# A change to a kernel

A Trainium2 kernel in Tile for eight cores. Each change is traced through the code before it is run; then its result is given, and at the end why.

## The inputs

From the reference program:

~~~python
kernel_name = 'mk_adj_resnorm_d2_adj_r2_7d6f2f'
~~~

The reference program's inputs, by name, type and shape, before any split over the cores:

~~~text
x: bfloat16 [2048, 512]
adj: bfloat16 [2048, 2048]
L0_gnn_W_seq: bfloat16 [512, 512]
L0_gnn_a1: bfloat16 [32]
L0_gnn_a2: bfloat16 [32]
L0_gnn_W_out: bfloat16 [512, 512]
L0_gnn_b_out: bfloat16 [512]
L1_gnn_W: bfloat16 [8, 512, 64]
L1_gnn_a1: bfloat16 [8, 64]
L1_gnn_a2: bfloat16 [8, 64]
L1_gnn_W1: bfloat16 [256, 512]
L1_gnn_b1: bfloat16 [256]
L1_gnn_W2: bfloat16 [128, 256]
L1_gnn_b2: bfloat16 [128]
L1_gnn_W3: bfloat16 [256, 128]
L1_gnn_b3: bfloat16 [256]
L1_gnn_W4: bfloat16 [512, 256]
L1_gnn_b4: bfloat16 [512]
~~~

## The kernel

This version passes the check below.

~~~python
import contextlib
import concourse.bass as bass
import concourse.tile as tile
from concourse import mybir
from concourse.masks import make_identity
from concourse.kernels.custom_comms.mesh import tile_mesh_alltoall_device
from concourse.kernels.custom_comms.subchip_allgather import get_dma_mask_from_physical
from concourse.libnrt import PhysicalAddress
from concourse.replica_groups import logical_to_physical_core_id
BF = mybir.dt.bfloat16
F32 = mybir.dt.float32
A = mybir.AluOpType
AF = mybir.ActivationFunctionType
COMPUTE = {
    mybir.EngineType.PE, mybir.EngineType.DVE, mybir.EngineType.Activation, mybir.EngineType.Pool,
}
GROUPS = [list(range(8))]
N = 2048
D = 512
NT = N // 128
CLAMP = 40.0
EPS = 1e-5
PLAN0 = (
    "D0 A2 D5 D1 D8 P0 xS0 M1 xS1 D3 E1 xS2 M5 xS3 M8 E5 A6 P2 E0 M3 E8 A10 D4 E3 M6 A12 "
    "D13 E6 P10 D9 E2 M13 A7 M12 E13 M9 A14 E12 P4 E10 M7 E9 A15 M14 E7 D16 E14 A20 D11 D17 P16 E4 "
    "M11 A23 M20 E11 M17 A21 E20 D19 P15 E17 E16 D25 A18 M21 M19 E21 A26 M18 E19 P23 E15 M25 E18 A29 M26 E25 "
    "D22 A24 E26 xV D28 P29 E23 M22 A27 xW M24 E22 M28 E24 xY A30 M27 E28 E29 D31 E27 M30 M31 E30 E31 "
)
PLAN1 = (
    "A1 D2 D6 M2 A0 P1 M6 E2 D11 A8 E6 D9 M11 A3 M8 E11 P0 E1 M9 A4 E8 D7 E9 D14 A5 D10 "
    "M4 P3 E0 A12 M14 E4 M5 E14 A13 M12 E5 P7 M10 E3 E12 M13 E10 D15 E13 M15 E7 E15 "
)
def input_shard_spec():
    return {"x": (("core_a", "core_b", "hbm"), None)}
def kernel(tc, ins, outs):
    nc = tc.nc
    out = outs[0]
    with (
        tc.sbuf_pool(name="const", bufs=1) as cp,
        tc.sbuf_pool(name="work", bufs=1) as wp,
        tc.sbuf_pool(name="ring", bufs=4) as rp,
        tc.psum_pool(name="acc", bufs=1) as ap_,
        tc.psum_pool(name="ps", bufs=4) as pp,
    ):
        ident = cp.tile([128, 128], BF, name="ident")
        x_sb = cp.tile([128, 2, D], BF, name="x_sb")
        w0 = cp.tile([128, 4, D], BF, name="w0")
        wo = cp.tile([128, 4, D], BF, name="wo")
        w1g = cp.tile([128, 4, 8, 64], BF, name="w1g")
        m1t = cp.tile([128, 4, 256], BF, name="m1t")
        m2t = cp.tile([128, 2, 128], BF, name="m2t")
        m3t = cp.tile([128, 1, 256], BF, name="m3t")
        m4t = cp.tile([128, 2, 512], BF, name="m4t")
        adjT = cp.tile([128, NT, N], BF, name="adjT")
        av1 = cp.tile([128, 2, 4], BF, name="av1")
        bo = cp.tile([1, D], BF, name="bo")
        b4 = cp.tile([1, D], BF, name="b4")
        b123 = cp.tile([128, 5], BF, name="b123")
        bias = cp.tile([128, 5], F32, name="bias")
        ones = cp.tile([1, 128], BF, name="ones")
        col1 = cp.tile([128, 1], BF, name="col1")
        wz = cp.tile([128, 512], BF, name="wz")
        nc.vector.memset(wz[:], 0.0)
        make_identity(nc, ident[:])
        nc.vector.memset(ones[:], 1.0)
        nc.vector.memset(col1[:], 1.0)
        def warm(n, after=None):
            src = wz[:] if after is None else after
            t = pp.tile([128, 512], F32, name="warm", tag="warm", bufs=1)
            for _ in range(n):
                nc.tensor.matmul(t[:], lhsT=wz[:, 0:128], rhs=src, start=True, stop=True, skip_group_check=True)
        warm(12)
        arow = cp.tile([1, 2, 32], BF, name="arow")
        for i, nm in enumerate(("L0_gnn_a1", "L0_gnn_a2")):
            nc.scalar.dma_start(arow[:, i, :], ins[nm][:].unsqueeze(0))
        nc.scalar.preload_act_table_set("natural_log_exp_and_others")
        def adj_load(j0, j1):
            nc.sync.dma_start_transpose(adjT[:, j0:j1, :], ins["adj"][:, j0 * 128 : j1 * 128])
        def late_loads():
            for kt in range(4):
                nc.sync.dma_start(
                    w1g[:, kt], ins["L1_gnn_W"][:, kt * 128 : kt * 128 + 128, :].rearrange("h p d -> p h d")
                )
            with nc.allow_non_contiguous_dma(reason="small vectors"):
                for i, nm in enumerate(("L1_gnn_a1", "L1_gnn_a2")):
                    nc.sync.dma_start(av1[:, i], ins[nm][:, :].flatten().rearrange("(q p) -> p q", p=128))
                nc.sync.dma_start(b123[:, 0:2], ins["L1_gnn_b1"][:].rearrange("(m p) -> p m", p=128))
                nc.sync.dma_start(b123[:, 2:3], ins["L1_gnn_b2"][:].unsqueeze(1))
                nc.sync.dma_start(b123[:, 3:5], ins["L1_gnn_b3"][:].rearrange("(m p) -> p m", p=128))
            nc.sync.dma_start(wo[:], ins["L0_gnn_W_out"][:, :].rearrange("(k p) f -> p k f", p=128))
            nc.sync.dma_start(bo[:], ins["L0_gnn_b_out"][:].unsqueeze(0))
            nc.sync.dma_start(b4[:], ins["L1_gnn_b4"][:].unsqueeze(0))
        ab0 = cp.tile([128, 4, 32], BF, name="ab0")
        ab1 = cp.tile([128, 4, 16], BF, name="ab1")
        sel = cp.tile([128, 2, 128], BF, name="sel")
        epsc = cp.tile([128, 1], F32, name="epsc")
        nc.vector.memset(sel[:], 0.0)
        for i in range(2):
            for g in range(4):
                o = (g // 2) * 4 + 2 * i + g % 2
                nc.vector.memset(sel[32 * g : 32 * g + 32, i, o : o + 121 : 40], 1.0)
        nc.vector.memset(ab1[:], 0.0)
        nc.vector.memset(epsc[:], EPS)
        f1 = ab1[:].rearrange("p a b -> p (a b)")
        def early_vectors(arow):
            arep = cp.tile([1, 2, 4, 32], BF, name="arep")
            nc.vector.tensor_copy(arep[:], arow[:].unsqueeze(2).to_broadcast([1, 2, 4, 32]))
            ac = pp.tile([128, 2], F32, name="ac", tag="ps")
            for i in range(2):
                nc.tensor.matmul(
                    ac[:, i : i + 1], lhsT=arep[:, i].rearrange("p a b -> p (a b)"), rhs=ones[:, 0:1],
                    start=True, stop=True,
                )
            acs = cp.tile([128, 2], F32, name="acs")
            nc.vector.tensor_copy(acs[:], ac[:])
            t0 = cp.tile([128, 128], BF, name="abt")
            nc.vector.tensor_scalar(t0[:], sel[:, 0, :], acs[:, 0:1], None, A.mult)
            nc.vector.scalar_tensor_tensor(
                ab0[:].rearrange("p a b -> p (a b)"), sel[:, 1, :], acs[:, 1:2], t0[:], A.mult, A.add
            )
        def late_vectors():
            nc.vector.tensor_copy(bias[:], b123[:])
            for i in range(2):
                for g in range(2):
                    o = 2 * g + i
                    nc.vector.tensor_copy(f1[64 * g : 64 * g + 64, o : o + 61 : 20], av1[64 * g : 64 * g + 64, i, :])
        def transpose_weight(w, name):
            wT = wp.tile([128, 4, D], BF, name=name + "T", tag="wT")
            for q in range(4):
                t = pp.tile([128, 4, 128], BF, name="tp", tag="ps")
                for kt in range(4):
                    nc.tensor.transpose(t[:, kt, :], w[:, kt, q * 128 : q * 128 + 128], ident[:])
                cpy = nc.vector.tensor_copy if q % 2 == 0 else nc.scalar.copy
                cpy(wT[:, q, :], t[:].rearrange("p a b -> p (a b)"))
            return wT
        def fold_sums(wT, ab, ncol):
            ps = pp.tile([128, 4, ncol], F32, name="fold", tag="ps")
            for kt in range(4):
                for q in range(4):
                    nc.tensor.matmul(
                        ps[:, kt, :], lhsT=wT[:, q, kt * 128 : kt * 128 + 128], rhs=ab[:, q, :],
                        start=(q == 0), stop=(q == 3),
                    )
            return ps
        def fold_copy(ps, ncol, name):
            wa = cp.tile([128, 4, ncol], BF, name=name + "A")
            nc.vector.tensor_copy(wa[:], ps[:])
            return wa
        def fold(wT, ab, ncol, name):
            return fold_copy(fold_sums(wT, ab, ncol), ncol, name)
        def transpose_rows(src, name, evac=None):
            dst = wp.tile([128, 4, 2, 128], BF, name=name, tag="tr", bufs=2)
            for rb in range(2):
                t = pp.tile([128, 4, 128], BF, name="tp", tag="ps")
                for k in range(4):
                    nc.tensor.transpose(t[:, k, :], src(rb, k), ident[:])
                if evac is not None:
                    evac(dst[:, :, rb, :], t[:])
                elif rb == 0:
                    nc.vector.tensor_copy(dst[:, :, rb, :], t[:])
                else:
                    nc.scalar.copy(dst[:, :, rb, :], t[:])
            return dst
        def project(xT, w, get_wa, nh, name):
            width = 32 + 2 * nh
            snd = wp.tile([128, 8, 2, width], F32, name=name + "snd", tag="snd")
            rcv = cp.tile([128, 8, 2, width], F32, name=name + "rcv")
            sb = snd[:].rearrange("p s b w -> p (s b w)").bitcast(BF).rearrange("p (s b w) -> p s b w", s=8, b=2)
            wa = None
            for rb in range(2):
                ps = pp.tile([128, D], F32, name="proj", tag="ps")
                for k in range(4):
                    nc.tensor.matmul(ps[:], lhsT=xT[:, k, rb, :], rhs=w[:, k, :], start=(k == 0), stop=(k == 3))
                v = ps[:].rearrange("p (s c) -> p s c", s=8)
                if rb == 0:
                    nc.vector.tensor_copy(sb[:, :, rb, 0:64], v)
                    wa = get_wa()
                else:
                    nc.scalar.copy(sb[:, :, rb, 0:64], v)
            ss = pp.tile([128, 2, 8, 2 * nh], F32, name="score", tag="ps")
            for rb in range(2):
                for k in range(4):
                    nc.tensor.matmul(ss[:, rb], lhsT=xT[:, k, rb, :], rhs=wa[:, k, :], start=(k == 0), stop=(k == 3))
            nc.vector.tensor_copy(snd[:, :, :, 32:].rearrange("p s b w -> p b s w"), ss[:])
            tile_mesh_alltoall_device(
                tc,
                rcv[:].rearrange("p r b w -> p r (b w)"),
                snd[:].rearrange("p r b w -> p r (b w)"),
                replica_groups=GROUPS,
            )
            return rcv, sb
        def out_of_range(s2, nh, name):
            mx = wp.tile([128, 2], F32, name=name + "mx")
            bad = wp.tile([128, 1], BF, name=name + "bad")
            cnt = wp.tile([1, 1], mybir.dt.int32, name=name + "cnt")
            s2v = s2.rearrange("p j h -> p h j")
            nc.vector.tensor_reduce(mx[:, 0:1], s2v, mybir.AxisListType.XY, A.max)
            nc.vector.tensor_reduce(mx[:, 1:2], s2v, mybir.AxisListType.XY, A.min)
            nc.vector.tensor_scalar(mx[:, 1:2], mx[:, 1:2], -1.0, mx[:, 0:1], A.mult, A.max)
            nc.vector.tensor_scalar(bad[:], mx[:, 0:1], mx[:, 1:2], CLAMP, A.max, A.is_gt)
            t = pp.tile([1, 1], F32, name="cnt", tag="ps")
            nc.tensor.matmul(t[:], lhsT=bad[:], rhs=col1[:], start=True, stop=True)
            nc.vector.tensor_copy(cnt[:], t[:])
            return nc.values_load(cnt[:], min_val=0, max_val=128)
        def attend_true_max(rcv, nh, dh, layer, hid, name):
            r32 = rcv[:].rearrange("p r b w -> p (r b) w")
            rbf = rcv[:].rearrange("p r b w -> p (r b w)").bitcast(BF).rearrange("p (j w) -> p j w", j=NT)
            s1 = r32[:, :, 32 : 32 + nh]
            s2 = r32[:, :, 32 + nh : 32 + 2 * nh]
            big = 65500.0 if layer == 0 else 9e15
            at = (lambda h: bass.ds(h, 1)) if nh > 1 else (lambda h: slice(0, 1))
            parts = [wp.tile([128, NT], BF, name=name + "sp%d" % i) for i in range(3)]
            rest = wp.tile([128, NT], F32, name=name + "rest")
            s1h = wp.tile([128, NT], F32, name=name + "s1h")
            seq = wp.tile([128, NT, dh], BF, name=name + "seq")
            with tc.For_i(0, nh, 1) if nh > 1 else contextlib.nullcontext(0) as h:
                nc.vector.tensor_copy(rest[:].unsqueeze(2), s2[:, :, at(h)])
                nc.vector.tensor_copy(s1h[:].unsqueeze(2), s1[:, :, at(h)])
                nc.vector.tensor_copy(
                    seq[:], rbf[:, :, bass.ds(h * dh, dh)] if nh > 1 else rbf[:, :, 0:dh]
                )
                for i in range(3):
                    nc.vector.tensor_copy(parts[i][:], rest[:])
                    if i < 2:
                        nc.vector.tensor_tensor(rest[:], rest[:], parts[i][:], A.subtract)
                S2 = [rp.tile([128, 1024], F32, name="S2" + name, tag="ep", bufs=3) for _ in range(2)]
                for c in range(4):
                    ub = pp.tile([128, 512], F32, name="ub", tag="ps")
                    for j in range(4):
                        for i in range(3):
                            nc.tensor.matmul(
                                ub[:, j * 128 : j * 128 + 128],
                                lhsT=parts[i][:, 4 * c + j : 4 * c + j + 1].to_broadcast([128, 128]),
                                rhs=ident[:], start=(i == 0), stop=(i == 2),
                            )
                    nc.vector.tensor_copy(S2[c // 2][:, c % 2 * 512 : c % 2 * 512 + 512], ub[:])
                with tc.For_i(0, NT, 1) as it:
                    an = rp.tile([128, N], BF, name="t" + name, tag="e", bufs=8)
                    nc.sync.dma_start(an[:], ins["adj"][bass.ds(it * 128, 128), :])
                    m = wp.tile([128, 7], F32, name="fm", tag="fm")
                    nc.vector.tensor_copy(m[:, 6:7], s1h[:, bass.ds(it, 1)])
                    es = []
                    for c in range(2):
                        e = rp.tile([128, 1024], F32, name="t" + name, tag="e", bufs=8)
                        f = rp.tile([128, 1024], F32, name="t" + name, tag="e", bufs=8)
                        ac = an[:, c * 1024 : c * 1024 + 1024]
                        nc.vector.tensor_scalar(f[:], S2[c][:], m[:, 6:7], None, A.add)
                        nc.vector.scalar_tensor_tensor(e[:], f[:], 0.2, f[:], A.mult, A.max)
                        if layer:
                            nc.vector.tensor_scalar(f[:], ac, 0.0, None, A.is_gt)
                            nc.vector.tensor_scalar(f[:], f[:], big, -big, A.mult, A.add)
                        else:
                            nc.vector.tensor_scalar(f[:], ac, big, -big, A.mult, A.add)
                        nc.vector.tensor_tensor(e[:], e[:], f[:], A.add)
                        nc.vector.tensor_reduce(m[:, c : c + 1], e[:], mybir.AxisListType.X, A.max)
                        es.append(e)
                    nc.vector.tensor_scalar(m[:, 0:1], m[:, 0:1], m[:, 1:2], -1.0, A.max, A.mult)
                    p = rp.tile([128, N], BF, name="e" + name, tag="e", bufs=8)
                    for c in range(2):
                        nc.scalar.activation(
                            p[:, c * 1024 : c * 1024 + 1024], es[c][:], AF.Exp, bias=m[:, 0:1], accum_out=m[:, 2 + c : 3 + c]
                        )
                    nc.vector.tensor_tensor(m[:, 4:5], m[:, 2:3], m[:, 3:4], A.add)
                    nc.vector.reciprocal(m[:, 5:6], m[:, 4:5])
                    pT = rp.tile([128, NT, 128], BF, name="e" + name, tag="ep", bufs=3)
                    for q in range(4):
                        t = pp.tile([128, 4, 128], BF, name="tp", tag="ps")
                        for k in range(4):
                            jt = 4 * q + k
                            nc.tensor.transpose(t[:, k, :], p[:, jt * 128 : jt * 128 + 128], ident[:])
                        nc.vector.tensor_copy(pT[:, 4 * q : 4 * q + 4, :], t[:])
                    o = pp.tile([128, dh], F32, name="fo", tag="ps")
                    for jt in range(NT):
                        nc.tensor.matmul(
                            o[:], lhsT=pT[:, jt, :], rhs=seq[:, jt, :], start=(jt == 0), stop=(jt == NT - 1)
                        )
                    nc.vector.tensor_scalar(hid[:, bass.ds(it, 1), at(h), :], o[:].unsqueeze(1).unsqueeze(1), m[:, 5:6], None, A.mult)
        def attend(rcv, nh, dh, plan, hid, hr, name, nwarm, hooks=None, closing=None):
            r32 = rcv[:].rearrange("p r b w -> p (r b) w")
            rbf = rcv[:].rearrange("p r b w -> p (r b w)").bitcast(BF).rearrange("p (j w) -> p j w", j=NT)
            s1 = r32[:, :, 32 : 32 + nh]
            s2 = r32[:, :, 32 + nh : 32 + 2 * nh]
            s12c = wp.tile([128, NT, 2 * nh], F32, name=name + "s12c")
            ucol = wp.tile([128, NT, nh], BF, name=name + "ucol")
            wcol = wp.tile([128, NT, nh], F32, name=name + "wcol")
            nwcol = wp.tile([128, NT, nh], F32, name=name + "nwcol")
            es2 = wp.tile([128, NT, nh], F32, name=name + "es2")
            el2 = wp.tile([128, NT, nh], F32, name=name + "el2")
            V = wp.tile([128, NT, nh, dh + 1], BF, name=name + "V", tag="V")
            L = wp.tile([128, NT, nh, dh + 1], BF, name=name + "L", tag="L")
            U = [wp.tile([128, N], BF, name=name + "U%d" % h, tag="U%d" % h) for h in range(nh)]
            s12 = r32[:, :, 32 : 32 + 2 * nh]
            nc.vector.tensor_scalar(s12c[:], s12, CLAMP, -CLAMP, A.min, A.max)
            s1c, s2c = s12c[:, :, 0:nh], s12c[:, :, nh : 2 * nh]
            nc.scalar.activation(ucol[:], s1c, AF.Exp, scale=0.8)
            nc.scalar.activation(wcol[:], s2c, AF.Exp, scale=-0.8)
            nc.vector.tensor_scalar(nwcol[:], wcol[:], -1.0, None, A.mult)
            nc.scalar.activation(es2[:], s2c, AF.Exp)
            nc.scalar.activation(el2[:], s2c, AF.Exp, scale=0.2)
            thirds = ((0, 8, nc.vector.tensor_copy), (8, 12, nc.scalar.copy), (12, 16, nc.vector.tensor_copy))
            halves = ((0, 8, nc.vector.tensor_copy), (8, 16, nc.scalar.copy))
            for h in range(nh):
                for j0, j1, cpy in halves if h else thirds:
                    ub = pp.tile([128, (j1 - j0) * 128], BF, name="ub", tag="ps")
                    for j in range(j0, j1):
                        nc.tensor.transpose(
                            ub[:, (j - j0) * 128 : (j - j0) * 128 + 128],
                            ucol[:, j, h : h + 1].to_broadcast([128, 128]), ident[:],
                        )
                    cpy(U[h][:, j0 * 128 : j1 * 128], ub[:])
            for dst, f in ((V, es2), (L, el2)):
                nc.gpsimd.tensor_tensor(
                    dst[:, :, :, 0:dh], rbf[:, :, 0:64].rearrange("p j (h d) -> p j h d", h=nh),
                    f[:].unsqueeze(3).to_broadcast([128, NT, nh, dh]), A.mult,
                )
                nc.gpsimd.tensor_copy(dst[:, :, :, dh : dh + 1], f[:].unsqueeze(3))
            far = out_of_range(s2, nh, name)
            acc = ap_.tile([128, 3, 512], F32, name="acc", tag="acc")
            cell = nh * (dh + 1)
            per = 7 if nh == 2 else 6
            started = set()
            def accumulate(lhs, rhs, h, last):
                for ib in range(NT):
                    b, c = divmod(ib, per)
                    o = c * cell + h * (dh + 1)
                    nc.tensor.matmul(
                        acc[:, b, o : o + dh + 1], lhsT=lhs[:, ib * 128 : ib * 128 + 128], rhs=rhs,
                        start=b not in started, stop=last, skip_group_check=True,
                    )
                    started.add(b)
            tokens = plan.split()
            units = {}
            pool_last = [int(t[1:]) for t in tokens if t[0] == "P"][-1]
            with tc.manual_schedule(engines=COMPUTE):
                for pos, token in enumerate(tokens):
                    if token[0] == "x":
                        hooks[token]()
                        continue
                    op, k = token[0], int(token[1:])
                    jt, h = divmod(k, nh)
                    if op in "AD":
                        tag, bufs = ("ep", 3) if "P%d" % k in tokens else ("e", 8)
                        e = units[k] = rp.tile([128, N], BF, name=tag + name, tag=tag, bufs=bufs)
                        if op == "A":
                            nc.scalar.activation(e[:], U[h][:], AF.Relu, bias=nwcol[:, jt, h : h + 1])
                        else:
                            nc.vector.tensor_scalar(e[:], U[h][:], wcol[:, jt, h : h + 1], None, A.max)
                    elif op in "MP":
                        eng = nc.gpsimd if op == "P" else nc.vector
                        eng.tensor_tensor(units[k][:], units[k][:], adjT[:, jt, :], A.mult)
                        if k == pool_last:
                            nc.gpsimd.memset(hr[:, 0, 0, 0:1], 0.0)
                    else:
                        if "A%d" % k in tokens:
                            accumulate(adjT[:, jt, :], L[:, jt, h, :], h, False)
                        accumulate(units[k], V[:, jt, h, :], h, pos == len(tokens) - 1)
                if closing is not None:
                    closing()
                warm(nwarm, units[int(tokens[-1][1:])][:, 0:512])
                vs, recs = [], []
                for b in range(3):
                    n = min(per, NT - per * b)
                    v = acc[:, b, 0 : n * cell].rearrange("p (i h d) -> p i h d", i=n, h=nh)
                    rec = wp.tile([128, per, nh, 1], F32, name=name + "rec%d" % b)
                    nc.vector.reciprocal(rec[:, :n], v[:, :, :, dh : dh + 1])
                    vs.append((v, n))
                    recs.append(rec)
                for b in range(2):
                    v, n = vs[b]
                    nc.vector.tensor_tensor(
                        hid[:, per * b : per * b + n], v[:, :, :, 0:dh], recs[b][:, :n].to_broadcast([128, n, nh, dh]), A.mult
                    )
                v, n = vs[2]
                for i in range(n):
                    for h in range(nh):
                        nc.scalar.activation(
                            hid[:, 2 * per + i, h, :], v[:, i, h, 0:dh], AF.Copy, scale=recs[2][:, i, h, :]
                        )
            with tc.If(far > 0, preferred_fallthrough_block=False):
                attend_true_max(rcv, nh, dh, 0 if nh == 2 else 1, hid, name)
        def to_rows(hid, hr, name, evac=None):
            tile_mesh_alltoall_device(
                tc, hr[:], hid[:].rearrange("p (s b) h d -> p s b (h d)", b=2), "R P S b c -> S P b R c",
                replica_groups=GROUPS,
            )
            return transpose_rows(
                lambda rb, k: hr[:, rb, 2 * k : 2 * k + 2, :].rearrange("p a b -> p (a b)"), name + "hT", evac
            )
        def moments(r):
            st = wp.tile([128, 6], F32, name="bnst", tag="bnst", bufs=2)
            mv = wp.tile([128, 2], F32, name="bnmv", tag="bnmv", bufs=2)
            nc.vector.bn_stats(st[:], r)
            nc.vector.bn_aggr(mv[:], st[:])
            return mv
        def inv_std(mv):
            ln = wp.tile([128, 1], F32, name="bnln", tag="bnln", bufs=2)
            rs = wp.tile([128, 1], F32, name="bnrs", tag="bnrs", bufs=2)
            nc.scalar.activation(ln[:], mv[:, 1:2], AF.Ln, bias=epsc[:])
            nc.scalar.activation(rs[:], ln[:], AF.Exp, scale=-0.5)
            return rs
        def layernorm(r, dst):
            mv = moments(r)
            rs = inv_std(mv)
            nc.vector.tensor_scalar(dst, r, mv[:, 0:1], rs[:], A.subtract, A.mult)
        with tc.manual_schedule(engines={mybir.EngineType.SP}):
            nc.sync.dma_start(w0[:], ins["L0_gnn_W_seq"][:, :].rearrange("(k p) f -> p k f", p=128))
            nc.sync.dma_start(x_sb[:], ins["x"][:, :].rearrange("(b p) f -> p b f", p=128))
            adj_load(0, 1)
            adj_load(1, 2)
            w0T = transpose_weight(w0[:], "w0")
            xT = transpose_rows(lambda rb, k: x_sb[:, rb, k * 128 : k * 128 + 128], "xT")
            early_vectors(arow)
            rcv0, snd0 = project(xT, w0[:], lambda: fold(w0T, ab0, 32, "w0"), 2, "l0")
            stage = adjT[:, NT - 2 : NT, :].rearrange("p j (i c) -> p (j i c)", c=256).rearrange("p (i c) -> p i c", c=256)
            nc.sync.dma_start(stage, ins["adj"][:, 256:512].rearrange("(i p) c -> p i c", p=128))
            for j in range(4, 12, 2):
                adj_load(j, j + 2)
            nc.sync.dma_start_transpose(m1t[:], ins["L1_gnn_W1"][:, :])
            nc.sync.dma_start_transpose(m2t[:], ins["L1_gnn_W2"][:, :])
            nc.sync.dma_start_transpose(m3t[:], ins["L1_gnn_W3"][:, :])
            nc.sync.dma_start_transpose(m4t[:], ins["L1_gnn_W4"][:, :])
            adj_load(12, 14)
        warm(4, snd0[:, :, 0, 0:64])
        w1v = w1g[:].rearrange("p k h d -> p k (h d)")
        def stage_transpose(q):
            jt, c = divmod(q, 2)
            t = late_ps["s%d" % q] = pp.tile([128, 1024], BF, name="tp", tag="ps")
            for i in range(8):
                nc.tensor.transpose(
                    t[:, i * 128 : i * 128 + 128], stage[:, 8 * c + i, jt * 128 : jt * 128 + 128], ident[:]
                )
        def stage_copy(q):
            jt, c = divmod(q, 2)
            if q == 0:
                stage_transpose(0)
                stage_transpose(1)
            elif q == 2:
                stage_transpose(2)
                stage_transpose(3)
            nc.scalar.copy(adjT[:, 2 + jt, c * 1024 : c * 1024 + 1024], late_ps["s%d" % q][:])
            if q == 3:
                with tc.manual_schedule(engines={mybir.EngineType.SP}):
                    adj_load(NT - 2, NT)
                    late_loads()
        w1T = wp.tile([128, 4, D], BF, name="w1T", tag="wT")
        late_ps = {}
        def late_transpose(q):
            t = late_ps[q] = pp.tile([128, 4, 128], BF, name="tp", tag="ps")
            for kt in range(4):
                nc.tensor.transpose(t[:, kt, :], w1v[:, kt, q * 128 : q * 128 + 128], ident[:])
        def late_copy(q):
            nc.scalar.copy(w1T[:, q, :], late_ps[q][:].rearrange("p a b -> p (a b)"))
        def weight_mean():
            t = late_ps["m"] = pp.tile([128, D], F32, name="wm", tag="ps")
            for k in range(4):
                nc.tensor.matmul(t[:], lhsT=mean512[:], rhs=w1v[:, k, :], start=(k == 0), stop=(k == 3))
        def weight_mean_copy():
            nc.scalar.copy(wmean[:], late_ps["m"][:])
        def closing0():
            for q in range(4):
                late_transpose(q)
            for q in range(4):
                late_copy(q)
            for rb in range(2):
                nc.scalar.activation(
                    xc[:, rb, :], x_sb[:, rb, :], AF.Identity, bias=shift1[:], scale=-1.0 / D, accum_out=xmean[:, rb : rb + 1]
                )
            for rb in range(2):
                nc.scalar.activation(xc[:, rb, :], x_sb[:, rb, :], AF.Identity, bias=xmean[:, rb : rb + 1])
            ps = fold_sums(w1T, ab1, 16)
            nc.scalar.copy(wa[:], ps[:])
            nc.scalar.copy(waf[:], ps[:])
        wa = cp.tile([128, 4, 16], BF, name="wa")
        waf = cp.tile([128, 4, 16], F32, name="waf")
        mean512 = cp.tile([128, 128], BF, name="mean512")
        nc.gpsimd.memset(mean512[:], 1.0 / D)
        shift1 = cp.tile([128, 1], F32, name="shift1")
        nc.gpsimd.memset(shift1[:], -1.0 / D)
        wmean = cp.tile([128, D], F32, name="wmean")
        xmean = cp.tile([128, 2], F32, name="xmean")
        xc = cp.tile([128, 2, D], F32, name="xc")
        hooks0 = {"xV": late_vectors, "xW": weight_mean, "xY": weight_mean_copy}
        for q in range(4):
            hooks0["xS%d" % q] = lambda q=q: stage_copy(q)
        hr = [cp.tile([128, 2, 8, 64], BF, name="hr%d" % i) for i in range(2)]
        hb0 = wp.tile([128, NT, 2, 32], BF, name="hb0")
        attend(rcv0, 2, 32, PLAN0, hb0, hr[0], "l0", 14, hooks0, closing0)
        x1 = wp.tile([128, 2, D], F32, name="x1")
        x1b = wp.tile([128, 2, D], BF, name="x1b")
        x1lo = wp.tile([128, 2, D], BF, name="x1lo")
        w1c = cp.tile([128, 4, D], BF, name="w1c")
        def fill(n):
            t = pp.tile([128, 512], F32, name="warm", tag="warm", bufs=1)
            for _ in range(n):
                nc.tensor.matmul(t[:, 0:128], lhsT=wz[:, 0:128], rhs=wz[:, 0:128], start=True, stop=True, skip_group_check=True)
        with tc.manual_schedule(engines={mybir.EngineType.PE, mybir.EngineType.DVE, mybir.EngineType.Activation}):
            wam = pp.tile([128, 16], F32, name="wam", tag="ps")
            for k in range(4):
                nc.tensor.matmul(wam[:], lhsT=mean512[:], rhs=wa[:, k, :], start=(k == 0), stop=(k == 3))
            wams = cp.tile([128, 16], F32, name="wams")
            nc.vector.tensor_copy(wams[:], wam[:])
            wac = cp.tile([128, 4, 16], BF, name="wac")
            nc.vector.tensor_tensor(wac[:], waf[:], wams[:].unsqueeze(1).to_broadcast([128, 4, 16]), A.subtract)
            ys = []
            for rb in range(2):
                y = pp.tile([128, D], F32, name="y", tag="ps")
                nc.tensor.matmul(y[:], lhsT=ones[:], rhs=bo[:], start=True, stop=False)
                ys.append(y)
            hT = to_rows(hb0, hr[0], "l0")
            nc.gpsimd.tensor_tensor(w1c[:], w1v, wmean[:].unsqueeze(1).to_broadcast([128, 4, D]), A.subtract)
            for rb in range(2):
                for k in range(4):
                    nc.tensor.matmul(ys[rb][:], lhsT=hT[:, k, rb, :], rhs=wo[:, k, :], start=False, stop=(k == 3))
            exs = [wp.tile([128, D], F32, name="ex%d" % rb) for rb in range(2)]
            zs = [wp.tile([128, D], BF, name="z%d" % rb) for rb in range(2)]
            for rb in range(2):
                nc.scalar.activation(exs[rb][:], ys[rb][:], AF.Exp)
                nc.vector.scalar_tensor_tensor(xc[:, rb, :], ys[rb][:], 0.0, xc[:, rb, :], A.max, A.add)
                nc.vector.scalar_tensor_tensor(zs[rb][:], exs[rb][:], 1.0, xc[:, rb, :], A.min, A.add)
            zT = wp.tile([128, 4, 2, 128], BF, name="zT", tag="tr", bufs=2)
            for rb in range(2):
                fill(10)
                t = pp.tile([128, 4, 128], BF, name="tp", tag="ps")
                for k in range(4):
                    nc.tensor.transpose(t[:, k, :], zs[rb][:, k * 128 : k * 128 + 128], ident[:])
                nc.scalar.copy(zT[:, :, rb, :], t[:])
            mv = [moments(zs[rb][:]) for rb in range(2)]
            rs = [inv_std(mv[rb]) for rb in range(2)]
            snd1 = wp.tile([128, 8, 2, 34], F32, name="l1snd", tag="snd")
            rcv1 = cp.tile([128, 8, 2, 34], F32, name="l1rcv")
            sb = snd1[:].rearrange("p s b w -> p (s b w)").bitcast(BF).rearrange("p (s b w) -> p s b w", s=8, b=2)
            ss = pp.tile([128, 2, 8, 2], F32, name="score", tag="ps")
            pr = []
            for rb in range(2):
                ps = pp.tile([128, D], F32, name="proj", tag="ps")
                for k in range(4):
                    nc.tensor.matmul(ps[:], lhsT=zT[:, k, rb, :], rhs=w1c[:, k, :], start=(k == 0), stop=(k == 3))
                for k in range(4):
                    nc.tensor.matmul(ss[:, rb], lhsT=zT[:, k, rb, :], rhs=wac[:, k, :], start=(k == 0), stop=(k == 3))
                pr.append(ps[:].rearrange("p (s c) -> p s c", s=8))
            nc.vector.tensor_scalar(sb[:, :, 0, 0:64], pr[0], rs[0][:], None, A.mult)
            nc.scalar.activation(sb[:, 0:4, 1, 0:64], pr[1][:, 0:4], AF.Copy, scale=rs[1][:])
            nc.vector.tensor_scalar(sb[:, 4:8, 1, 0:64], pr[1][:, 4:8], rs[1][:], None, A.mult)
            for rb in range(2):
                nc.vector.tensor_scalar(snd1[:, :, rb, 32:], ss[:, rb], rs[rb][:], None, A.mult)
            for rb in range(2):
                nc.gpsimd.tensor_scalar(x1[:, rb, :], zs[rb][:], mv[rb][:, 0:1], rs[rb][:], A.subtract, A.mult)
            tile_mesh_alltoall_device(
                tc, rcv1[:].rearrange("p r b w -> p r (b w)"), snd1[:].rearrange("p r b w -> p r (b w)"),
                replica_groups=GROUPS,
            )
            for rb in range(2):
                nc.scalar.copy(x1b[:, rb, :], x1[:, rb, :])
                nc.vector.tensor_tensor(x1lo[:, rb, :], x1[:, rb, :], x1b[:, rb, :], A.subtract)
        warm(10, sb[:, :, 0, 0:64])
        hid1 = wp.tile([128, NT, 1, 64], BF, name="hid1")
        attend(rcv1, 1, 64, PLAN1, hid1, hr[1], "l1", 10)
        def elu_evac(dst, src):
            e = wp.tile([128, 512], F32, name="eh", tag="eh", bufs=2)
            e = e[:].rearrange("p (a b) -> p a b", a=4)
            nc.scalar.activation(e, src, AF.Exp)
            nc.vector.tensor_scalar(e, e, -1.0, 0.0, A.add, A.min)
            nc.vector.tensor_tensor(dst, src, e, A.max)
        o1 = wp.tile([128, 2, 2, 128], BF, name="o1")
        o2 = wp.tile([128, 1, 2, 128], BF, name="o2")
        o3 = wp.tile([128, 2, 2, 128], BF, name="o3")
        yo = wp.tile([128, 2, D], BF, name="yo")
        with tc.manual_schedule(engines={mybir.EngineType.PE, mybir.EngineType.DVE, mybir.EngineType.Activation}):
            ym = [pp.tile([128, D], F32, name="y2", tag="ps") for _ in range(2)]
            for rb in range(2):
                nc.tensor.matmul(ym[rb][:], lhsT=ones[:], rhs=b4[:], start=True, stop=False)
                nc.tensor.matmul(ym[rb][:], lhsT=ident[:], rhs=x1b[:, rb, :], start=False, stop=False)
            for rb in range(2):
                nc.tensor.matmul(ym[rb][:], lhsT=ident[:], rhs=x1lo[:, rb, :], start=False, stop=False)
            eT = to_rows(hid1, hr[1], "l1", elu_evac)
            mlp = ap_.tile([128, 3, 512], F32, name="mlp", tag="acc")
            def dense(nk, nm, wT, src, rb, bank, at):
                for m in range(nm):
                    for k in range(nk):
                        nc.tensor.matmul(
                            mlp[:, bank, at + 128 * m : at + 128 * m + 128], lhsT=wT[:, k, m * 128 : m * 128 + 128],
                            rhs=src[:, k, rb, :], start=(k == 0), stop=(k == nk - 1), skip_group_check=True,
                        )
            def relu(dst, rb, m, bank, at, bcol, on_act):
                ps = mlp[:, bank, at + 128 * m : at + 128 * m + 128]
                bcol += m
                if on_act:
                    nc.scalar.activation(dst[:, m, rb, :], ps, AF.Relu, bias=bias[:, bcol : bcol + 1])
                else:
                    nc.vector.tensor_scalar(dst[:, m, rb, :], ps, bias[:, bcol : bcol + 1], 0.0, A.add, A.max)
            def close(rb):
                for k in range(2):
                    nc.tensor.matmul(ym[rb][:], lhsT=o3[:, k, rb, :], rhs=m4t[:, k, :], start=False, stop=(k == 1))
            def apply(rb, mv, rs):
                for c in range(2):
                    v = slice(c * 256, c * 256 + 256)
                    nc.vector.tensor_scalar(yo[:, rb, v], ym[rb][:, v], mv[:, 0:1], rs[:], A.subtract, A.mult)
            fill(20)
            dense(4, 2, m1t, eT, 0, 0, 0)
            relu(o1, 0, 0, 0, 0, 0, True)
            relu(o1, 0, 1, 0, 0, 0, False)
            fill(6)
            dense(2, 1, m2t, o1, 0, 0, 256)
            relu(o2, 0, 0, 0, 256, 2, False)
            dense(4, 2, m1t, eT, 1, 1, 0)
            relu(o1, 1, 0, 1, 0, 0, True)
            dense(1, 2, m3t, o2, 0, 2, 0)
            relu(o3, 0, 0, 2, 0, 3, True)
            relu(o3, 0, 1, 2, 0, 3, False)
            relu(o1, 1, 1, 1, 0, 0, False)
            fill(6)
            close(0)
            dense(2, 1, m2t, o1, 1, 1, 256)
            relu(o2, 1, 0, 1, 256, 2, True)
            mv0 = moments(ym[0][:])
            dense(1, 2, m3t, o2, 1, 2, 256)
            relu(o3, 1, 0, 2, 256, 3, True)
            rs0 = inv_std(mv0)
            relu(o3, 1, 1, 2, 256, 3, False)
            close(1)
            apply(0, mv0, rs0)
            mv1 = moments(ym[1][:])
            rs1 = inv_std(mv1)
            apply(1, mv1, rs1)
        H = D // 2
        every = adjT[:, 0:4, :].rearrange("p j (r c f) -> p (j r c) f", r=2, c=4).rearrange("p (c r) f -> p c r f", c=4)
        yv = yo[:].rearrange("p b (c f) -> p (b c) f", c=2)
        with tc.collective(replica_groups=GROUPS, sems=4, shared_outs=[every]) as cc:
            for arm in tc.SwitchCoreId([mybir.EngineType.Pool], n=256):
                rank = arm.logical % 8
                phys = [
                    logical_to_physical_core_id(arm.logical - rank + r, arm.node_id_4 & 1, trn_type="TRN2")
                    for r in range(8)
                ]
                root = PhysicalAddress.from_phys(phys[0])
                masks = [get_dma_mask_from_physical(p, phys[0]) for p in phys]
                for c in range(4 if rank else 0):
                    cc.remote_dma(
                        every[:, c, rank], yv[:, c, :], remote_sem=cc.sems[c], pid=root.pnc, routing_id=root.rid,
                        dma_engine_mask=masks[rank],
                    )
                if rank == 0:
                    cc.wait_entry_barrier(synchronizes=[every])
                    for c in range(4):
                        cc.wait_inc(cc.sems[c], sum(m.bit_count() for m in masks[1:]), acquire=[every[:, c]])
        ov = out[:, :].rearrange("(r b p) (c f) -> b c p r f", b=2, p=128, c=2)
        for c in range(4):
            if c % 2 == 0:
                nc.sync.dma_start(out[c * 64 : c * 64 + 128, :], yo[:, c // 2, :])
            nc.sync.dma_start(ov[c // 2, c % 2][:, 1:8, :], every[:, c, 1:8, :])
~~~

## The check

Each version is built for the chip and then run in the instruction-level simulator with its race detector on. The run must end, and the outputs must be finite and agree with the reference within bounds. A version can fail by a data race, a semaphore race, a deadlock, NaN or inf, wrong values, a read of memory that it has not written, or a refusal by the build. The simulator fills memory that was never written with NaN and refuses most reads of bytes that still belong to an earlier tile. Tile gives a tile its slot at its first write; tiles of one tag take their slots in the order in which the code first writes them, while other ready work may be reordered; a deadlock over slots is found when the kernel is built. The race detector takes semaphore waits and drains, with what follows from them, as order. Queue order serves between TensorE's matmuls and transposes, except in the row-tile case below; on another engine it does not order a compute instruction's write after an earlier compute instruction's read, whatever the distance. It also counts as data races, when nothing orders them, two engines on one PSUM bank and 32-partition quadrant, reads included; two matmuls from different row tiles of one tiling mode into one bank and quadrant; and two Pool instructions in which different Q7 cores both read or both write the same 16 partitions, the cores being counted from each operand's start partition. A wait on an engine's compute instruction covers its earlier compute instructions. Most reads of SBUF or PSUM bytes last written under another tensor's name are refused, padding included.

## Change 1, to the kernel above

~~~diff
--- before.py
+++ after.py
@@ -21,10 +21,10 @@
 CLAMP = 40.0
 EPS = 1e-5
 PLAN0 = (
-    "D0 A2 D5 D1 D8 P0 xS0 M1 xS1 D3 E1 xS2 M5 xS3 M8 E5 A6 P2 E0 M3 E8 A10 D4 E3 M6 A12 "
-    "D13 E6 P10 D9 E2 M13 A7 M12 E13 M9 A14 E12 P4 E10 M7 E9 A15 M14 E7 D16 E14 A20 D11 D17 P16 E4 "
-    "M11 A23 M20 E11 M17 A21 E20 D19 P15 E17 E16 D25 A18 M21 M19 E21 A26 M18 E19 P23 E15 M25 E18 A29 M26 E25 "
-    "D22 A24 E26 xV D28 P29 E23 M22 A27 xW M24 E22 M28 E24 xY A30 M27 E28 E29 D31 E27 M30 M31 E30 E31 "
+    "D0 xU M0 A2 D1 E0 D3 xS0 P2 M1 xS1 D6 E1 xS2 D12 xS3 D11 D8 A9 M6 P3 E2 M11 E6 A5 M9 "
+    "E11 A4 M8 E9 P12 E3 M5 E8 A14 D13 E5 D16 M13 A15 P4 M14 E12 E13 A7 M16 E14 D18 E16 A10 M7 P15 "
+    "M18 E4 A17 E7 M10 E18 D19 A22 E10 M17 P19 E15 D28 A21 M22 E17 D31 E22 A24 D30 D27 P21 D29 E19 A23 M24 "
+    "M28 E24 A20 M23 E28 P30 A26 M31 E21 xW M20 A25 E23 M26 E20 M27 E31 xY E26 M25 E30 E27 M29 E25 xV E29 "
 )
 PLAN1 = (
     "A1 D2 D6 M2 A0 P1 M6 E2 D11 A8 E6 D9 M11 A3 M8 E11 P0 E1 M9 A4 E8 D7 E9 D14 A5 D10 "
@@ -275,7 +275,7 @@
                             o[:], lhsT=pT[:, jt, :], rhs=seq[:, jt, :], start=(jt == 0), stop=(jt == NT - 1)
                         )
                     nc.vector.tensor_scalar(hid[:, bass.ds(it, 1), at(h), :], o[:].unsqueeze(1).unsqueeze(1), m[:, 5:6], None, A.mult)
-        def attend(rcv, nh, dh, plan, hid, hr, name, nwarm, hooks=None, closing=None):
+        def attend(rcv, nh, dh, plan, hid, hr, name, nwarm, pool_after, hooks=None, closing=None):
             r32 = rcv[:].rearrange("p r b w -> p (r b) w")
             rbf = rcv[:].rearrange("p r b w -> p (r b w)").bitcast(BF).rearrange("p (j w) -> p j w", j=NT)
             s1 = r32[:, :, 32 : 32 + nh]
@@ -297,10 +297,8 @@
             nc.vector.tensor_scalar(nwcol[:], wcol[:], -1.0, None, A.mult)
             nc.scalar.activation(es2[:], s2c, AF.Exp)
             nc.scalar.activation(el2[:], s2c, AF.Exp, scale=0.2)
-            thirds = ((0, 8, nc.vector.tensor_copy), (8, 12, nc.scalar.copy), (12, 16, nc.vector.tensor_copy))
-            halves = ((0, 8, nc.vector.tensor_copy), (8, 16, nc.scalar.copy))
-            for h in range(nh):
-                for j0, j1, cpy in halves if h else thirds:
+            def build_u(h, parts):
+                for j0, j1, cpy in parts:
                     ub = pp.tile([128, (j1 - j0) * 128], BF, name="ub", tag="ps")
                     for j in range(j0, j1):
                         nc.tensor.transpose(
@@ -308,6 +306,7 @@
                             ucol[:, j, h : h + 1].to_broadcast([128, 128]), ident[:],
                         )
                     cpy(U[h][:, j0 * 128 : j1 * 128], ub[:])
+            build_u(0, ((0, 8, nc.vector.tensor_copy), (8, 12, nc.scalar.copy), (12, 16, nc.vector.tensor_copy)))
             for dst, f in ((V, es2), (L, el2)):
                 nc.gpsimd.tensor_tensor(
                     dst[:, :, :, 0:dh], rbf[:, :, 0:64].rearrange("p j (h d) -> p j h d", h=nh),
@@ -330,9 +329,11 @@
                     started.add(b)
             tokens = plan.split()
             units = {}
-            pool_last = [int(t[1:]) for t in tokens if t[0] == "P"][-1]
             with tc.manual_schedule(engines=COMPUTE):
                 for pos, token in enumerate(tokens):
+                    if token == "xU":
+                        build_u(1, ((0, 8, nc.vector.tensor_copy), (8, 16, nc.scalar.copy)))
+                        continue
                     if token[0] == "x":
                         hooks[token]()
                         continue
@@ -348,14 +349,14 @@
                     elif op in "MP":
                         eng = nc.gpsimd if op == "P" else nc.vector
                         eng.tensor_tensor(units[k][:], units[k][:], adjT[:, jt, :], A.mult)
-                        if k == pool_last:
-                            nc.gpsimd.memset(hr[:, 0, 0, 0:1], 0.0)
                     else:
                         if "A%d" % k in tokens:
                             accumulate(adjT[:, jt, :], L[:, jt, h, :], h, False)
                         accumulate(units[k], V[:, jt, h, :], h, pos == len(tokens) - 1)
+                nc.gpsimd.memset(hr[:, 0, 0, 0:1], 0.0)
+                pool_after()
                 if closing is not None:
-                    closing()
+                    closing[0]()
                 warm(nwarm, units[int(tokens[-1][1:])][:, 0:512])
                 vs, recs = [], []
                 for b in range(3):
@@ -376,6 +377,8 @@
                         nc.scalar.activation(
                             hid[:, 2 * per + i, h, :], v[:, i, h, 0:dh], AF.Copy, scale=recs[2][:, i, h, :]
                         )
+                if closing is not None:
+                    closing[1]()
             with tc.If(far > 0, preferred_fallthrough_block=False):
                 attend_true_max(rcv, nh, dh, 0 if nh == 2 else 1, hid, name)
         def to_rows(hid, hr, name, evac=None):
@@ -432,11 +435,8 @@
         def stage_copy(q):
             jt, c = divmod(q, 2)
             if q == 0:
-                stage_transpose(0)
-                stage_transpose(1)
-            elif q == 2:
-                stage_transpose(2)
-                stage_transpose(3)
+                for i in range(4):
+                    stage_transpose(i)
             nc.scalar.copy(adjT[:, 2 + jt, c * 1024 : c * 1024 + 1024], late_ps["s%d" % q][:])
             if q == 3:
                 with tc.manual_schedule(engines={mybir.EngineType.SP}):
@@ -456,39 +456,36 @@
                 nc.tensor.matmul(t[:], lhsT=mean512[:], rhs=w1v[:, k, :], start=(k == 0), stop=(k == 3))
         def weight_mean_copy():
             nc.scalar.copy(wmean[:], late_ps["m"][:])
-        def closing0():
+        def center_weights():
+            nc.gpsimd.tensor_tensor(w1c[:], w1v, wmean[:].unsqueeze(1).to_broadcast([128, 4, D]), A.subtract)
+        def weight_transposes():
             for q in range(4):
                 late_transpose(q)
+        def weight_fold():
             for q in range(4):
                 late_copy(q)
-            for rb in range(2):
-                nc.scalar.activation(
-                    xc[:, rb, :], x_sb[:, rb, :], AF.Identity, bias=shift1[:], scale=-1.0 / D, accum_out=xmean[:, rb : rb + 1]
-                )
-            for rb in range(2):
-                nc.scalar.activation(xc[:, rb, :], x_sb[:, rb, :], AF.Identity, bias=xmean[:, rb : rb + 1])
             ps = fold_sums(w1T, ab1, 16)
             nc.scalar.copy(wa[:], ps[:])
             nc.scalar.copy(waf[:], ps[:])
         wa = cp.tile([128, 4, 16], BF, name="wa")
         waf = cp.tile([128, 4, 16], F32, name="waf")
+        one_row = cp.tile([1, D], BF, name="one_row")
+        nc.gpsimd.memset(one_row[:], 1.0)
+        minus1 = cp.tile([128, 1], F32, name="minus1")
+        nc.gpsimd.memset(minus1[:], -1.0)
         mean512 = cp.tile([128, 128], BF, name="mean512")
         nc.gpsimd.memset(mean512[:], 1.0 / D)
-        shift1 = cp.tile([128, 1], F32, name="shift1")
-        nc.gpsimd.memset(shift1[:], -1.0 / D)
         wmean = cp.tile([128, D], F32, name="wmean")
-        xmean = cp.tile([128, 2], F32, name="xmean")
-        xc = cp.tile([128, 2, D], F32, name="xc")
+        w1c = cp.tile([128, 4, D], BF, name="w1c")
         hooks0 = {"xV": late_vectors, "xW": weight_mean, "xY": weight_mean_copy}
         for q in range(4):
             hooks0["xS%d" % q] = lambda q=q: stage_copy(q)
         hr = [cp.tile([128, 2, 8, 64], BF, name="hr%d" % i) for i in range(2)]
         hb0 = wp.tile([128, NT, 2, 32], BF, name="hb0")
-        attend(rcv0, 2, 32, PLAN0, hb0, hr[0], "l0", 14, hooks0, closing0)
+        attend(rcv0, 2, 32, PLAN0, hb0, hr[0], "l0", 14, center_weights, hooks0, (weight_transposes, weight_fold))
         x1 = wp.tile([128, 2, D], F32, name="x1")
         x1b = wp.tile([128, 2, D], BF, name="x1b")
         x1lo = wp.tile([128, 2, D], BF, name="x1lo")
-        w1c = cp.tile([128, 4, D], BF, name="w1c")
         def fill(n):
             t = pp.tile([128, 512], F32, name="warm", tag="warm", bufs=1)
             for _ in range(n):
@@ -505,56 +502,71 @@
             for rb in range(2):
                 y = pp.tile([128, D], F32, name="y", tag="ps")
                 nc.tensor.matmul(y[:], lhsT=ones[:], rhs=bo[:], start=True, stop=False)
+                nc.tensor.matmul(y[:], lhsT=ones[:], rhs=one_row[:], start=False, stop=False)
                 ys.append(y)
+            lnp = ap_.tile([128, 3, 512], F32, name="lnp", tag="acc")
+            scores = lnp[:, 2, 0:32].rearrange("p (b s c) -> p b s c", b=2, s=8)
+            begun = []
+            def layer1_sums(src, rb, first):
+                for k in range(4):
+                    nc.tensor.matmul(
+                        lnp[:, rb, :], lhsT=src[:, k, rb, :], rhs=w1c[:, k, :], start=first and k == 0,
+                        stop=not first and k == 3, skip_group_check=True,
+                    )
+                for k in range(4):
+                    nc.tensor.matmul(
+                        lnp[:, 2, rb * 16 : rb * 16 + 16], lhsT=src[:, k, rb, :], rhs=wac[:, k, :], start=not begun,
+                        stop=not first and k == 3, skip_group_check=True,
+                    )
+                    begun.append(k)
+            layer1_sums(xT, 0, True)
             hT = to_rows(hb0, hr[0], "l0")
-            nc.gpsimd.tensor_tensor(w1c[:], w1v, wmean[:].unsqueeze(1).to_broadcast([128, 4, D]), A.subtract)
             for rb in range(2):
                 for k in range(4):
                     nc.tensor.matmul(ys[rb][:], lhsT=hT[:, k, rb, :], rhs=wo[:, k, :], start=False, stop=(k == 3))
+            layer1_sums(xT, 1, True)
             exs = [wp.tile([128, D], F32, name="ex%d" % rb) for rb in range(2)]
-            zs = [wp.tile([128, D], BF, name="z%d" % rb) for rb in range(2)]
-            for rb in range(2):
-                nc.scalar.activation(exs[rb][:], ys[rb][:], AF.Exp)
-                nc.vector.scalar_tensor_tensor(xc[:, rb, :], ys[rb][:], 0.0, xc[:, rb, :], A.max, A.add)
-                nc.vector.scalar_tensor_tensor(zs[rb][:], exs[rb][:], 1.0, xc[:, rb, :], A.min, A.add)
-            zT = wp.tile([128, 4, 2, 128], BF, name="zT", tag="tr", bufs=2)
-            for rb in range(2):
-                fill(10)
+            els = [wp.tile([128, D], BF, name="el%d" % rb) for rb in range(2)]
+            zs = [wp.tile([128, D], F32, name="z%d" % rb) for rb in range(2)]
+            elT = wp.tile([128, 4, 2, 128], BF, name="elT", tag="tr", bufs=2)
+            mv = []
+            for rb in range(2):
+                nc.scalar.activation(exs[rb][:], ys[rb][:], AF.Exp, bias=minus1[:])
+                nc.vector.scalar_tensor_tensor(els[rb][:], exs[rb][:], 1.0, ys[rb][:], A.min, A.max)
+                if rb:
+                    mv.append(moments(zs[0][:]))
+                nc.vector.tensor_tensor(zs[rb][:], els[rb][:], x_sb[:, rb, :], A.add)
+            mv.append(moments(zs[1][:]))
+            rs = []
+            for rb in range(2):
                 t = pp.tile([128, 4, 128], BF, name="tp", tag="ps")
                 for k in range(4):
-                    nc.tensor.transpose(t[:, k, :], zs[rb][:, k * 128 : k * 128 + 128], ident[:])
-                nc.scalar.copy(zT[:, :, rb, :], t[:])
-            mv = [moments(zs[rb][:]) for rb in range(2)]
-            rs = [inv_std(mv[rb]) for rb in range(2)]
+                    nc.tensor.transpose(t[:, k, :], els[rb][:, k * 128 : k * 128 + 128], ident[:])
+                nc.scalar.copy(elT[:, :, rb, :], t[:])
+            for rb in range(2):
+                rs.append(inv_std(mv[rb]))
+                layer1_sums(elT, rb, False)
             snd1 = wp.tile([128, 8, 2, 34], F32, name="l1snd", tag="snd")
             rcv1 = cp.tile([128, 8, 2, 34], F32, name="l1rcv")
             sb = snd1[:].rearrange("p s b w -> p (s b w)").bitcast(BF).rearrange("p (s b w) -> p s b w", s=8, b=2)
-            ss = pp.tile([128, 2, 8, 2], F32, name="score", tag="ps")
-            pr = []
-            for rb in range(2):
-                ps = pp.tile([128, D], F32, name="proj", tag="ps")
-                for k in range(4):
-                    nc.tensor.matmul(ps[:], lhsT=zT[:, k, rb, :], rhs=w1c[:, k, :], start=(k == 0), stop=(k == 3))
-                for k in range(4):
-                    nc.tensor.matmul(ss[:, rb], lhsT=zT[:, k, rb, :], rhs=wac[:, k, :], start=(k == 0), stop=(k == 3))
-                pr.append(ps[:].rearrange("p (s c) -> p s c", s=8))
+            pr = [lnp[:, rb, :].rearrange("p (s c) -> p s c", s=8) for rb in range(2)]
             nc.vector.tensor_scalar(sb[:, :, 0, 0:64], pr[0], rs[0][:], None, A.mult)
-            nc.scalar.activation(sb[:, 0:4, 1, 0:64], pr[1][:, 0:4], AF.Copy, scale=rs[1][:])
-            nc.vector.tensor_scalar(sb[:, 4:8, 1, 0:64], pr[1][:, 4:8], rs[1][:], None, A.mult)
-            for rb in range(2):
-                nc.vector.tensor_scalar(snd1[:, :, rb, 32:], ss[:, rb], rs[rb][:], None, A.mult)
-            for rb in range(2):
-                nc.gpsimd.tensor_scalar(x1[:, rb, :], zs[rb][:], mv[rb][:, 0:1], rs[rb][:], A.subtract, A.mult)
+            nc.scalar.activation(sb[:, :, 1, 0:64], pr[1], AF.Copy, scale=rs[1][:])
+            for rb in range(2):
+                nc.vector.tensor_scalar(snd1[:, :, rb, 32:], scores[:, rb], rs[rb][:], None, A.mult)
             tile_mesh_alltoall_device(
                 tc, rcv1[:].rearrange("p r b w -> p r (b w)"), snd1[:].rearrange("p r b w -> p r (b w)"),
                 replica_groups=GROUPS,
             )
             for rb in range(2):
+                nc.vector.tensor_scalar(x1[:, rb, :], zs[rb][:], mv[rb][:, 0:1], rs[rb][:], A.subtract, A.mult)
                 nc.scalar.copy(x1b[:, rb, :], x1[:, rb, :])
-                nc.vector.tensor_tensor(x1lo[:, rb, :], x1[:, rb, :], x1b[:, rb, :], A.subtract)
+        def x1_rest():
+            for rb in range(2):
+                nc.gpsimd.tensor_tensor(x1lo[:, rb, :], x1[:, rb, :], x1b[:, rb, :], A.subtract)
         warm(10, sb[:, :, 0, 0:64])
         hid1 = wp.tile([128, NT, 1, 64], BF, name="hid1")
-        attend(rcv1, 1, 64, PLAN1, hid1, hr[1], "l1", 10)
+        attend(rcv1, 1, 64, PLAN1, hid1, hr[1], "l1", 10, x1_rest)
         def elu_evac(dst, src):
             e = wp.tile([128, 512], F32, name="eh", tag="eh", bufs=2)
             e = e[:].rearrange("p (a b) -> p a b", a=4)
~~~

### Trace

1. Hunks in order:
- PLAN0 is rewritten: new unit order, new token `xU`, other Pool units (tags "e" bufs 8, "ep" bufs 3).
- `attend` gains `pool_after`; `build_u` splits U[0] and U[1] (tag "ps", 4 banks).
- `pool_last` is dropped; the `hr` memset moves after the loop; `closing` becomes a pair.
- `stage_copy(0)` now fills all four stage tiles (4 "ps" banks).
- `closing0` is split; `w1c` is computed on Pool earlier; `xc`, `xmean`, `shift1` go; `one_row`, `minus1` come.
- Layer-1 input sums: new PSUM tile `lnp` (tag "acc", 3 banks), long-lived `xT` (tag "tr", 2 slots), `els`, float32 `zs`, `elT`.
- `x1` moves to DVE, `x1lo` to Pool in `x1_rest`.

2. Is PLAN0 complete? The A/D tokens cover 0 to 31 once each. The Pool units are 2, 3, 12, 4, 15, 19, 21, 30; the other 24 have M. The E tokens are 0 1 2 6 11 9 3 8 5 12 13 14 16 4 7 18 10 15 17 22 19 24 28 21 23 20 31 26 30 27 25 29: 32 distinct. Each follows its M or P, for instance "P30 ... E30" and "M29 E25 xV E29". The last token is E29, so `int(tokens[-1][1:])` is 29. Complete.

3. Can a slot cycle appear? "ep": A2, D3, D12 fill 3; E2 stands before A4, leaving {3,12} and then {3,12,4}. E3 precedes A15, giving {12,4,15}. Near the end {19,21,30} is 3, with no further allocation. Never 4. "e": after A9 it holds {6,11,8,9}; at D13 {5,14,13}; the late peak is A25 with {31,27,29,23,20,26,25}, 7 of 8. No allocation waits on a unit whose M comes later on the same queue.

4. Is U[1] ready at first use? Odd units read U[1]; the first is D1, after `xU`. A2 has h=0. `build_u(1, ...)` allocates two "ps" banks, copied out on DVE and ACT, both ahead of D1 and `xS0`. PLAN1 has nh=1 and no `xU`, so `build_u(0, ...)` suffices.

5. Four stage tiles at once: `for i in range(4): stage_transpose(i)` needs all 4 "ps" banks. Earlier holders are the U pieces and `cnt`, each freed by a copy that precedes `xS0` in code. The four are freed by ACT copies at xS0 to xS3; between them PE meets only E1, whose operand is made by D1 and M1, with no "ps" tile. The next "ps" request is `xW`. No cycle.

6. adjT tiles 2 and 3 serve k=4 to 7. M6 comes after `xS3`; before it only M1 (jt 0) and P2 (jt 1) read adjT. M28 to M31 read tiles 14 and 15 after `adj_load(NT - 2, NT)`, code-ordered behind the stage transposes. The reads see the right data.

7. `w1c` on Pool reads `wmean`, written at `xY` by ACT from the bank filled at `xW`. The call comes after the loop, so the write is earlier. `w1c = cp.tile` now precedes `attend`. The fold reads `ab1`, filled at `xV`, before `weight_fold`. The four `late_transpose` banks fit, since `wm` was released by `xY`. Both closing parts stay outside the If.

8. `xT` in tag "tr": xT slot 0, hT slot 1; elT needs one released. `layer1_sums(xT, 1, True)` and the `ys` matmuls precede the elT copy and wait for nothing of elT's. No deadlock. In "ps": y0, y1, two hT tiles, then two el tiles once hT's are copied; `wam` is released by the `wams` copy.

9. `lnp` shares the "acc" slot: its first write waits for the acc readers, and attend 1's `acc` waits for lnp's readers. Banks: rb 0 in 0, rb 1 in 1, scores in 2. In bank 2, `start=not begun` is true only for rb 0, k 0. The Trainium skill's PSUM page says that clears bits over the whole bank; columns 16:32 thus overwrite first and add later. Banks 0 and 1 start once each, at k 0 of the xT pass; the elT pass has start False. Could this lose a partial sum? No other start falls into those banks between the passes.

10. Bank conflicts: DVE reads bank 0, ACT reads bank 1, DVE reads bank 2, after the writing matmuls. PE writing bank 1 while DVE reads bank 0 is a different bank. On `ys`, DVE's read depends on `exs` from ACT, so they do not overlap.

11. Values: y' = y+1 through `one_row`; exp(y'-1)=exp(y). max(min(exp(y),1), y+1) gives y+1 for y>0 and exp(y) for y<0, as exp(y) ≥ y+1: elu+1. z carries a constant 1, removed by the mean, and by `w1c`, whose column means are subtracted. x plus el through w1c equals z through w1c. The scores use `wac`, also centred. Rounding el near 1 to bf16 costs about 0.002 to 0.004 absolute, comparable with the former bf16 z. `x1` from float32 z is finer than before.

12. Operands: `scalar_tensor_tensor(els, exs, 1.0, ys)` has one PSUM input. `minus1` is float32 [128,1], memset on Pool. `one_row` is [1,512] at partition 0 like `ones`. Pool's `x1_rest` and `center_weights` touch SBUF only. Scores [128,8,2] match `snd1[:, :, rb, 32:]`.

13. SBUF is tight. Growth: els 2048 + zs 2048 + one_row 1024 + minus1 32 - xc 4096 - xmean 32 - shift1 32 = 992 bytes. Full sum padded to 32: const 107424 (adjT 65536, w0/wo/w1g/w1c 16384, hr 4096, rcv 4480, the rest 16928); work 59680 (wT 4096, tr 4096, snd 2304, V and L 4224, U 8192, ex/el/z 10240, x1 set 8192, eh 4096, the rest 14240); ring 11 × 4096 = 45056. Total 212160, against about 212,800 (224 KiB less the 16 KiB scratch and small reserves). It fits by about 650 bytes. Allocations inside the all-to-all helper are not printed.

14. The `hr` memset now follows the last P on Pool and precedes the all-to-all in code. It reads nothing and its bytes are overwritten. `x1_rest` reads x1 (DVE) and x1b (ACT), both written earlier; `x1lo` is read by PE only after attend 1.

15. Weighing: no fault is found. The riskiest new access is the unstarted score write for rb 1 in bank 2, closed by `start=not begun` on rb 0. The remaining risk is the space margin of about 650 bytes and unseen helper allocations. The forecast is a pass.

Verdict before the run: it passes the check (chance of passing: 83 in 100).

### Result

The version passed the check.

## Why change 1 passed

A near version read memory that it had not written, or went out of bounds:

~~~text
concourse.bass_interp.WorkerFailure: Worker process crashed during simulation: 1 (exit code 1), 2 (exit code 1), 3 (exit code 1), 4 (exit code 1), 5 (exit code 1), 6 (exit code 1), 7 (exit code 1), 8 (exit code 1)
Worker 1 raised RuntimeError: Attempt to read data for sbuf tensor wmean_295 (id: 43) accessed memory that's uninitialized
(The other workers' errors are in this exception's `raised`, and on stderr.)
~~~

From that version to this one:

~~~diff
--- before.py
+++ after.py
@@ -330,5 +330,4 @@
             tokens = plan.split()
             units = {}
-            pool_last = [int(t[1:]) for t in tokens if t[0] == "P"][-1]
             with tc.manual_schedule(engines=COMPUTE):
                 for pos, token in enumerate(tokens):
@@ -351,11 +350,10 @@
                         eng = nc.gpsimd if op == "P" else nc.vector
                         eng.tensor_tensor(units[k][:], units[k][:], adjT[:, jt, :], A.mult)
-                        if k == pool_last:
-                            nc.gpsimd.memset(hr[:, 0, 0, 0:1], 0.0)
-                            pool_after()
                     else:
                         if "A%d" % k in tokens:
                             accumulate(adjT[:, jt, :], L[:, jt, h, :], h, False)
                         accumulate(units[k], V[:, jt, h, :], h, pos == len(tokens) - 1)
+                nc.gpsimd.memset(hr[:, 0, 0, 0:1], 0.0)
+                pool_after()
                 if closing is not None:
                     closing[0]()
~~~

The place most easily broken is Pool's read of `wmean` in `center_weights`. Its only writer is `weight_mean_copy`, the hook at `xY`, which copies the bank filled at `xW`. In the new PLAN0 the last Pool unit is `P30`, and the order is "P30 A26 M31 E21 xW M20 A25 E23 M26 E20 M27 E31 xY".

The near version called `pool_after()` under `if k == pool_last:`, so at `P30`, before either hook had been traced. Tile derives dependencies from the order in which the code issues accesses. A read traced ahead of its first write therefore gets no wait for it, and `wmean` held nothing. The message names exactly that: `wmean_295` "accessed memory that's uninitialized".

The passing version calls `pool_after()` after the token loop, so the ACT copy at `xY` comes first and the Pool subtract waits for it. It still comes before `layer1_sums(xT, 0, True)`, the first reader of `w1c`. For layer 1, `x1_rest` reads `x1` and `x1b`, both written before `attend`, so either place would give it written data; the placement matters for layer 0. The deciding rule comes from the code's order together with the message.

On a chip. No chip run of this version is shown, and a pass in the simulator leaves that open.

The trace in hindsight. Step 7 decided it: `wmean` is "written at `xY` by ACT", and the call comes after the loop. Two steps contain false statements. Step 6 says that before `M6` "only M1 (jt 0) and P2 (jt 1) read adjT"; `M0` reads tile 0 there too. This is harmless, since tiles 2 and 3 remain untouched. Its "M28 to M31" also includes a token that does not exist: unit 30 is multiplied by `P30`, on Pool, and still after the load. Step 11 ends by calling `x1` "finer than before", which the code does not support: the float32 `zs` still carries the bf16 rounding of `els`, where before `zs` itself was rounded once to bf16. Step 15 names the score write in bank 2 as riskiest, while the near run shows the `wmean` read was the fragile one; step 7 had closed it. Step 13's byte counts recount to 212160, leaving about 650. It rested on unprinted allocations in the all-to-all helper, and the pass settles for the build that everything fits.

To carry over. When a callback is attached to a point in a reordered token plan, check that every tile it reads is first written by a token or hook that the code issues before that point; here the last Pool token came before the hook that fills `wmean`.
